# A change to a kernel

A Trainium2 kernel in raw Bass for eight cores. Each change is traced through the code before it is run; then its result is given, and at the end why.

## The inputs

From the reference program:

~~~python
kernel_name = 'mk_seq_preln_d1_jaxref_1024_e4e988'
~~~

The reference program's inputs, by name, type and shape, before any split over the cores:

~~~text
L0_attn_x: float32 [8, 2048, 1024]
L0_attn_Wq: float32 [1024, 1024]
L0_attn_bq: float32 [1024]
L0_attn_Wk: float32 [1024, 1024]
L0_attn_bk: float32 [1024]
L0_attn_Wv: float32 [1024, 1024]
L0_attn_bv: float32 [1024]
L0_attn_Wo: float32 [1024, 1024]
L0_attn_bo: float32 [1024]
L0_attn_g1: float32 [1024]
L0_attn_be1: float32 [1024]
L0_attn_W1: float32 [1024, 4096]
L0_attn_b1: float32 [4096]
L0_attn_W2: float32 [4096, 1024]
L0_attn_b2: float32 [1024]
L0_attn_g2: float32 [1024]
L0_attn_be2: float32 [1024]
L0_ffn_fast_b: float32 [16, 16]
L0_ffn_w_fc: float32 [4096, 1024]
L0_ffn_w_proj: float32 [1024, 4096]
L0_ffn_u: float32 [4096, 16]
L0_ffn_v: float32 [16, 1024]
L0_ffn_gate: float32 []
~~~

## The kernel

This version passes the check below. Parts that the changes do not touch are left out, as marked.

~~~python
import contextlib
import numpy as np
import concourse.bass as bass
import concourse.mybir as mybir
from concourse.bass_utils import run_bass_kernel_spmd
F32 = mybir.dt.float32
BF16 = mybir.dt.bfloat16
AF = mybir.ActivationFunctionType
ALU = mybir.AluOpType
AX = mybir.AxisListType
S, D, FF, NH, HD = 2048, 1024, 4096, 16, 64
ND, NF, NT = D // 128, FF // 128, S // 128
# ... lines 13 to 18 left out
SLABS = []
for _s in range(NT):
    SLABS += [("w1", 2 * _s, _s), ("w1", 2 * _s + 1, _s)]
    if 1 <= _s <= ND:
        SLABS.append(("wq", _s - 1, _s))
N_LOOP1 = len(SLABS)
for _s in range(2 * NT):
    SLABS.append(("w2", _s, NT + _s))
WQ_LAST = max(n for n, sl in enumerate(SLABS) if sl[0] == "wq")
def slab_buf(n):
    return n % 2 if n < N_LOOP1 else 0
def slab_turn(n):
    return sum(1 for m in range(n + 1) if slab_buf(m) == slab_buf(n))
def out_index(n):
    return sum(1 for sl in SLABS[:n] if sl[0] != "wq")
STAGES = []
for _kind, _g in [("W1", 0), ("W2", 0), ("W1", 1), ("W2", 1), ("FC", 0), ("PJ", 0),
                  ("W1", 2), ("W2", 2), ("FC", 1), ("PJ", 1), ("W1", 3), ("W2", 3),
                  ("FC", 2), ("PJ", 2), ("FC", 3), ("PJ", 3)]:
    if _kind in ("W1", "FC"):
        STAGES.append((_kind, _g, 0, NF))
    else:
        for _h in range(2):
            STAGES.append((_kind, _g, _h, 16 if _kind == "W2" else 8))
RING0 = [sum(st[3] for st in STAGES[:k]) for k in range(len(STAGES) + 1)]
MAIN0 = [NF * sum(1 for st in STAGES[:k] if st[0] in ("W1", "FC")) for k in range(len(STAGES) + 1)]
HALF0 = [4 * sum(1 for st in STAGES[:k] if st[0] in ("W2", "PJ")) for k in range(len(STAGES) + 1)]
# ... lines 46 to 56 stand in the diff
    def __init__(self, eng, sem):
        self.eng, self.sem, self.n = eng, sem, 0
    def after(self, ins):
        ins.then_inc(self.sem, 1)
        self.n += 1
        self.eng.wait_ge(self.sem, self.n)
# ... lines 63 to 66 left out
    def need(self, n):
        self.eng.wait_ge(self.sem, n)
def build_program():
    nc = bass.Bass("TRN2", target_bir_lowering=False)
    def ext(name, shape):
        return nc.dram_tensor(name, shape, F32, kind="ExternalInput").ap()
# ... lines 73 to 86 left out
    w1s_d = nc.dram_tensor("w1s", [NF, 128, 2048], BF16).ap()
    w2s_d = nc.dram_tensor("w2s", [2, NF // 2, 128, 2, 2, 512], BF16).ap()
    fcs_d = nc.dram_tensor("fcs", [NF, 128, 1152], BF16).ap()
    pjs_d = nc.dram_tensor("pjs", [2, NF // 4, 128, 4, 512], BF16).ap()
    a_d = nc.dram_tensor("a_res", [S, D], F32).ap()
    x1_d = nc.dram_tensor("x1_res", [S, D], F32).ap()
# ... lines 93 to 95 left out
    with contextlib.ExitStack() as ctx:
        en = ctx.enter_context
        def sem(name):
            return en(nc.semaphore(name))
        T_t = en(nc.sbuf_tensor("T", [128, 16384], F32))
        H_t = en(nc.sbuf_tensor("H", [128, 16384], F32))
        R_t = en(nc.sbuf_tensor("R", [128, 19456], F32))
# ... lines 103 to 115 left out
        veps, rs = col[:, 263:264], col[:, 264:265]
        negone, gate_c, fsum, nthr = col[:, 265:266], col[:, 266:267], col[:, 268:272], col[:, 272:273]
        fadd = col[:, 273:274]
        bnh = col[:, 274:298]
# ... lines 120 to 125 stand in the diff
            return ps[:, b * 512:(b + 1) * 512]
        def bankb(b):
            return psb[:, b * 1024:(b + 1) * 1024]
        def R(o, n=1024):
# ... lines 130 to 140 left out
        ZHL = Rb(13312)
        QHL = [Rb(13312), Rb(18432)]
# ... lines 143 to 160 left out
        ZH = [Rb(8192 + 512 * t, 512) for t in range(4)]
        ZL = [Rb(10240 + 512 * t, 512) for t in range(4)]
# ... lines 163 to 175 left out
        ws_in = [sem("ws_in0"), sem("ws_in1")]
        ws_hi, ws_split = sem("ws_hi"), sem("ws_split")
        wo_out = [sem("wo_out0"), sem("wo_out1")]
        consts, idb_ok, vfb_mm, vfb_ok = sem("consts"), sem("idb_ok"), sem("vfb_mm"), sem("vfb_ok")
# ... lines 180 to 185 stand in the diff
            sem("kq_rn"), sem("kq_n"))
        q_hi, q_lo, bq_in, bq_ok = sem("q_hi"), sem("q_lo"), sem("bq_in"), sem("bq_ok")
        wof_in, m_mm, m_hi, m_lo = sem("wof_in"), sem("m_mm"), sem("m_hi"), sem("m_lo")
        ps_in, ps_abs = [sem("ps_in0"), sem("ps_in1")], sem("ps_abs")
        xo_in, xo_b, orow_in = [sem("xo_in0"), sem("xo_in1")], sem("xo_b"), sem("orow_in")
        o_mm, p_ev, a_var, a_rs, a_ok, a_hi, a_lo = (
            sem("o_mm"), sem("p_ev"), sem("a_var"), sem("a_rs"), sem("a_ok"), sem("a_hi"),
            sem("a_lo"))
        a_out = [sem("a_out0"), sem("a_out1")]
        ring_in = [sem(f"ring_in{j}") for j in range(NR)]
        pe_step, tmp_ok, hp, half_ev = sem("pe_step"), sem("tmp_ok"), sem("hp"), sem("half_ev")
# ... lines 197 to 206 left out
        y_out = [sem(f"y_out{j}") for j in range(3)]
        l_x_in, x1_out = [sem("l_x_in0"), sem("l_x_in1")], [sem("x1_out0"), sem("x1_out1")]
        l_xb, l_v1, l_rs1, l_x1, l_v2, l_rs2, l_z, l_zh, l_zl = (
            sem("l_xb"), sem("l_v1"), sem("l_rs1"), sem("l_x1"), sem("l_v2"), sem("l_rs2"),
# ... lines 211 to 216 stand in the diff
                w1_part = min(done, NF // 2)
                eng.wait_ge(wo_out[b], 16 * w1_part + 32 * (done - w1_part))
        def wait_all_slabs(eng):
            for b in range(2):
                eng.wait_ge(wo_out[b], 16 * (NF // 2) + 32 * (NF // 2))
        PIECES = []
        for k, (kind, g, h, _) in enumerate(STAGES):
            if kind in ("W2", "PJ"):
                PIECES += [(kind, g, h, t) for t in range(4)]
        def y_stores_before(q, b):
            return sum(1 for j in range(q) if j % 3 == b and PIECES[j][0] == "PJ")
        def prog_sync(sy):
            def load_x(s):
                sy.dma_start(out=XS, in_=x_d[s * 128:(s + 1) * 128, :]).then_inc(x_in, 16)
            def load_slab(n):
                kind, i, _ = SLABS[n]
                if kind == "w1":
                    src = w1t_d[i].rearrange("p k f -> p (k f)")
                elif kind == "wq":
                    src = wq_d[i * 128:(i + 1) * 128, :]
                else:
                    src = w2_d[i * 128:(i + 1) * 128, :]
                sy.dma_start(out=WST[slab_buf(n)], in_=src).then_inc(ws_in[slab_buf(n)], 16)
            def store_slab(n):
                kind, i, _ = SLABS[n]
                o = out_index(n)
                sy.wait_ge(ws_split, n + 1)
                if kind == "w1":
                    sy.dma_start(out=w1s_d[i], in_=WOUT[o % 2]).then_inc(wo_out[o % 2], 16)
                elif kind == "w2":
                    w3 = WOUT[o % 2].rearrange("p (l c) -> p l c", l=2)
                    for h in range(2):
# ... lines 249 to 262 stand in the diff
                    sy.wait_ge(pw_split, m - 3)
                w = wv_d if m < ND else wk_d
                sy.dma_start(out=PST[m % 4], in_=w[(m % ND) * 128:(m % ND + 1) * 128, :]
                             ).then_inc(pw_in[m % 4], 16)
                if m == 5:
                    sy.dma_start(out=BV, in_=row("bv")).then_inc(bias_in, 16)
                    sy.dma_start(out=BK, in_=row("bk")).then_inc(bias_in, 16)
# ... lines 270 to 285 stand in the diff
            for k in range(ND):
                sy.dma_start(out=Wo[:, k * 1024:(k + 1) * 1024],
                             in_=wo_d[k * 128:(k + 1) * 128, :]).then_inc(wof_in, 16)
            def load_pj_stats(m):
# ... lines 290 to 293 left out
                             in_=wpj_d[j * 128:(j + 1) * 128, q * 512:(q + 1) * 512]
                             ).then_inc(ps_in[m % 2], 16)
            sy.wait_ge(kv_mm, NT)
            load_pj_stats(0)
# ... lines 298 to 303 stand in the diff
                if s == 12:
                    sy.wait_ge(m_mm, 2 * ND)
# ... lines 306 to 311 stand in the diff
            for k, (kind, g, h, ns) in enumerate(STAGES):
                for i in range(ns):
                    ring_src.append((kind, h, i))
            def load_ring(n):
                kind, h, i = ring_src[n]
                b = n % NR
                if kind == "W1":
                    src, dst = w1s_d[i], RINGb[b]
                elif kind == "W2":
                    src, dst = w2s_d[h, i].rearrange("p a l c -> p (a l c)"), RINGb[b]
                elif kind == "FC":
                    src, dst = fcs_d[i], RINGb[b][:, 0:1152]
                else:
                    src, dst = pjs_d[h, i].rearrange("p a c -> p (a c)"), RINGb[b]
                sy.dma_start(out=dst, in_=src).then_inc(ring_in[b], 16)
            sy.wait_ge(kq_mm, 4 * NT)
            sy.dma_start(out=G2, in_=row("g2")).then_inc(frow_in, 16)
# ... lines 329 to 339 stand in the diff
                                 in_=thr_pj, allow_slow_non_contiguous=True).then_inc(scr_out, 16)
                if s == 6:
                    sy.wait_ge(scr_out, 16)
                    sy.dma_start(out=SCROW, in_=scr_d.unsqueeze(0).partition_broadcast(128)
# ... lines 344 to 364 left out
            def store_pj(m):
                sy.wait_ge(pj_ot, m + 1)
                j, q = m // 4, m % 4
                for e in range(2):
                    sy.dma_start(out=pjs_d[j // 4, 2 * q + e, :, :,
# ... lines 370 to 377 stand in the diff
                    n = RING0[k] + i
                    if n + NR < RING0[-1]:
                        nk = ring_src[n + NR][0]
                        if nk == "W2" and n + NR == RING0[1]:
# ... lines 382 to 389 left out
                        sy.wait_ge(pe_step, n + 1)
                        load_ring(n + NR)
                    if k == 0:
                        if i + 2 < NF:
# ... lines 394 to 400 stand in the diff
                            store_fc(i - 1)
                    if k in (1, 2):
                        m = i if k == 1 else 16 + i
                        if m == 0:
# ... lines 405 to 407 left out
                                         in_=u_d.rearrange("(i p) r -> i p r", p=128)
                                         .transpose([1, 0, 2])).then_inc(u_in, 16)
                        if m + 2 < 32:
# ... lines 411 to 416 stand in the diff
                        if i % 4 == 3:
                            qd = i // 4
                            sy.wait_ge(u_ev, qd + 1)
# ... lines 420 to 423 left out
        def prog_pe(t):
            def transposes(j, src, b_hi=4, b_lo=5):
                hi, lo = src
                if j:
                    t.wait_ge(te_hi, j)
                for c in range(ND):
                    ins = t.transpose(bankb(b_hi)[:, c * 128:(c + 1) * 128],
                                      hi[:, c * 128:(c + 1) * 128], ident_b[:])
                ins.then_inc(tr_hi, 1)
                if j:
                    t.wait_ge(te_lo, j)
                for c in range(ND):
                    ins = t.transpose(bankb(b_lo)[:, c * 128:(c + 1) * 128],
                                      lo[:, c * 128:(c + 1) * 128], ident_b[:])
                ins.then_inc(tr_lo, 1)
            def both(buf):
                return buf[:, 0:1024], buf[:, 1024:2048]
            def project(s, b, j, wh, wl):
                ts = slice(s * 128, (s + 1) * 128)
                cols = slice(j * 512, (j + 1) * 512)
                for pi, (l, w) in enumerate(((0, wh), (1, wh), (0, wl))):
                    for k in range(ND):
                        ins = t.matmul(bank(b), T4[:, l, k, ts], wslab(w, k)[:, cols],
# ... lines 447 to 463 left out
            t.wait_ge(z_hi, 1)
            t.wait_ge(z_lo, 1)
            transposes(0, both(ZHL))
            t.wait_ge(pw_split, ND)
            t.wait_ge(consts, 1)
            for b in (6, 7):
# ... lines 470 to 487 stand in the diff
                for j in range(2):
                    if s:
                        t.wait_ge(kq_ev, 2 * (s - 1) + j + 1)
                    project(s, 2 + j, j, wk_h, wk_l).then_inc(kq_mm, 1)
            t.wait_ge(ws_split, WQ_LAST + 1)
            for s in range(NT):
                for j in range(2):
                    if s == 0:
                        t.wait_ge(v_ev, 2 * (NT - 1) + j + 1)
                    else:
                        t.wait_ge(kq_ev, 2 * NT + 2 * (s - 2) + j + 1)
# ... lines 499 to 508 stand in the diff
                        t.wait_ge(kvt_ok, 1)
                        t.wait_ge(wof_in, 16 * ND)
                    for j in range(2):
                        if p:
                            t.wait_ge(m_lo, 2 * (p - 1) + j + 1)
                        t.matmul(bank(6 + j), KVT[:, p * 128:(p + 1) * 128],
                                 Wo[:, p * 1024 + j * 512:p * 1024 + (j + 1) * 512],
# ... lines 516 to 536 stand in the diff
                for i in range(ns):
                    n = RING0[k] + i
                    slot = RINGb[n % NR]
                    if kind in ("W1", "FC"):
                        w = MAIN0[k] + i
                        b = base + i % 3
                        if i >= 3:
                            t.wait_ge(tmp_ok, w - 2)
                        elif k == 0:
                            t.wait_ge(p_ev, 2 * (NT - 2) + i + 1)
                        else:
                            t.wait_ge(half_ev, HALF0[k - 2] + i + 1)
                            if k - 1 in T2_STAGE:
                                t.wait_ge(t2_ok, T2_STAGE[k - 1] + 1)
# ... lines 551 to 559 stand in the diff
                                for c in range(ND):
                                    o = wl * 1024 + c * 128
                                    ins = t.matmul(bank(b), slot[:, o:o + 128],
                                                   T4[:, l, c, gcols],
                                                   start=(pi == 0 and c == 0),
                                                   stop=(pi == 2 and c == ND - 1))
                        else:
                            for l in range(2):
                                for c in range(ND):
                                    t.matmul(bank(b), slot[:, c * 128:(c + 1) * 128],
                                             T4[:, l, c, gcols], start=(l == 0 and c == 0),
# ... lines 571 to 574 left out
                    else:
                        t.wait_ge(ring_in[n % NR], 16 * (n // NR + 1))
                        per = 2 if kind == "W2" else 4
                        for e in range(per):
                            hi_i = i * per + e
                            if h == 0:
                                t.wait_ge(hp, MAIN0[k - 1] + hi_i + 1)
                            for tt in range(4):
                                if hi_i == 0:
                                    if h == 1:
                                        if tt == 0:
# ... lines 586 to 601 stand in the diff
                                        t.wait_ge(half_ev, HALF0[k - 2] + tt + 1)
                                b = base + tt
                                tk = slice(tt * 128, (tt + 1) * 128)
                                st_, sp_ = hi_i == 0, hi_i == NF - 1
                                hh, hl = h_pair(hi_i, 0)[:, tk], h_pair(hi_i, 1)[:, tk]
                                if kind == "W2":
# ... lines 608 to 611 left out
                                    ins = t.matmul(bank(b), hh, wl, start=False, stop=sp_)
                                else:
                                    wh = slot[:, e * 512:(e + 1) * 512]
# ... lines 615 to 625 stand in the diff
                                t.wait_ge(fc_tern, m + 1)
                                if m >= 2:
                                    t.wait_ge(fc_ot, m - 1)
# ... lines 629 to 633 left out
                    if k in (1, 2):
                        m0 = i if k == 1 else 16 + i
                        for m in ([m0 - 1] if i < 15 else [m0 - 1, m0]):
                            if m >= 0 and not (k == 2 and i == 0):
# ... lines 638 to 641 left out
                                if m in (0, 1):
                                    t.wait_ge(tmp_ok, MAIN0[1])
# ... lines 644 to 650 left out
                    if k == 3 and i % 4 == 2:
# ... lines 652 to 655 left out
                        else:
                            t.wait_ge(half_ev, HALF0[1] + 4)
                        for ii in range(4):
# ... lines 659 to 676 stand in the diff
                                ins = t.matmul(bank(other)[0:32, :], vfb[:, c * 32:(c + 1) * 32],
                                               T4[:, l, c, zc], start=(l == 0 and c == 0),
                                               stop=(l == 1 and c == ND - 1))
                        ins.then_inc(t2_mm, 1)
        def prog_act(a):
            st = Steps(a, act_own)
            def t_lo(j, s, b=5):
                a.wait_ge(tr_lo, j + 1)
                a.copy(T4[:, 1, :, s * 128:(s + 1) * 128],
                       bankb(b).rearrange("p (c t) -> p c t", c=ND)).then_inc(te_lo, 1)
            def z_affine(s):
                a.wait_ge(z_rs, s + 1)
# ... lines 689 to 696 stand in the diff
                w = wv_h if m < ND else wk_h
                a.copy(wslab(w, m % ND), PST[m % 4]).then_inc(pw_hi, 1)
            def slab_hi(n):
                kind, i, _ = SLABS[n]
# ... lines 701 to 710 left out
            def slabs_of(tile):
                for n, sl in enumerate(SLABS):
                    if sl[2] == tile:
                        slab_hi(n)
# ... lines 715 to 726 left out
            t_lo(0, 0)
# ... lines 728 to 731 left out
                p_hi(m)
            a.wait_ge(consts, 1)
            for s in range(NT):
# ... lines 735 to 742 stand in the diff
                if s == 0:
                    a.wait_ge(vfb_ok, 1)
                a.activation(Eb, Kb, AF.Exp, bias=negone).then_inc(kq_exp, 1)
                for n in slabs[2:]:
# ... lines 747 to 751 left out
                a.activation(PJST[m % 2], PJST[m % 2], AF.Abs, accum_out=pj_sum[:, m:m + 1]
                             ).then_inc(ps_abs, 1)
            for s in range(NT):
# ... lines 755 to 762 stand in the diff
                pj_abs(4 * s + 1)
                if 4 <= s < 4 + ND:
                    p = s - 4
                    if p == 0:
                        a.wait_ge(kv_mm, NT)
                    for j in range(2):
                        a.wait_ge(m_mm, 2 * p + j + 1)
# ... lines 770 to 789 stand in the diff
                if i == 0:
                    a.wait_ge(a_out[0], 16 * (NT // 2))
                else:
# ... lines 793 to 812 left out
            for k, (kind, g, h, ns) in enumerate(STAGES):
                base, other = 4 * (k % 2), 4 * ((k + 1) % 2)
                if k == 0:
                    fc_scale(0)
                for i in range(ns):
                    if kind in ("W1", "FC"):
                        w = MAIN0[k] + i
                        src = bank(base + i % 3)
                        a.wait_ge(pe_step, RING0[k] + i + 1)
                        if kind == "W1":
                            if w >= 2:
                                a.wait_ge(hp, w - 1)
                            a.activation(TMP[w % 2], src, AF.Gelu, bias=b1c[:, i:i + 1]
                                         ).then_inc(tmp_ok, 1)
                        else:
                            a.wait_ge(tmp_ok, w)
                            st.after(a.activation(RTMP, src, AF.Relu, scale=scn_fc[:, i:i + 1]))
                            a.wait_ge(hp, w - 1)
                            a.activation(TMP[w % 2], RTMP, AF.Square).then_inc(tmp_ok, 1)
                    if k == 0:
                        if i + 1 < NF:
# ... lines 834 to 842 stand in the diff
                        m0 = i if k == 1 else 16 + i
                        for m in ([m0 - 1] if i < 15 else [m0 - 1, m0]):
                            if m >= 0 and not (k == 2 and i == 0):
# ... lines 846 to 850 left out
                            a.wait_ge(ut_out, 16 * qd)
                        a.copy(UT[0:96, :], bankb(7)[0:96, 0:512]).then_inc(u_ev, 1)
                    if k in LN_STAGE and i % 8 == 5:
# ... lines 854 to 864 stand in the diff
                v.wait_ge(tr_hi, j + 1)
                v.tensor_copy(T4[:, 0, :, s * 128:(s + 1) * 128],
                              bankb(b).rearrange("p (c t) -> p c t", c=ND)).then_inc(te_hi, 1)
# ... lines 868 to 874 left out
            def z_low(s):
                v.wait_ge(z_hi, s + 1)
                v.tensor_tensor(ZHL[:, 1024:2048], XS, ZHL[:, 0:1024], ALU.subtract
                                ).then_inc(z_lo, 1)
# ... lines 879 to 883 left out
            def slab_lo(n):
                kind, i, _ = SLABS[n]
# ... lines 886 to 892 left out
            def slabs_of(tile):
                for n, sl in enumerate(SLABS):
                    if sl[2] == tile:
                        slab_lo(n)
# ... lines 897 to 920 left out
            t_hi(0, 0)
# ... lines 922 to 935 left out
            for s in range(NT):
# ... lines 937 to 939 left out
                    cols = slice(j * 512, (j + 1) * 512)
                    v.wait_ge(v_mm, 2 * s + j + 1)
                    v.tensor_tensor(Vb[:, cols], bank(j), BV[:, cols], ALU.add).then_inc(v_ev, 1)
# ... lines 943 to 950 stand in the diff
                    cols = slice(j * 512, (j + 1) * 512)
                    if j == 1 and s + 2 < NT:
                        z_low(s + 2)
# ... lines 954 to 957 left out
                for n in slabs[2:]:
# ... lines 959 to 961 left out
            def q_low(s):
                v.wait_ge(q_hi, s + 1)
                v.tensor_tensor(QHL[s % 2][:, 1024:2048], QN, QHL[s % 2][:, 0:1024], ALU.subtract
                                ).then_inc(q_lo, 1)
            v.wait_ge(bq_in, 16)
            st.after(v.tensor_scalar(BQ, BQ, 1.0, None, ALU.add))
            for s in range(NT):
# ... lines 969 to 974 left out
                slabs_of(NT + s)
                elu_u(NT + s, Qb)
                if s == 1:
                    v.wait_ge(kv_mm, NT)
                    v.memset(KVT, 0.0).then_inc(kvt_ok, 1)
                if s == 2:
                    v.wait_ge(kvt_ok, 1)
                    for p in range(ND):
                        src = bank(6 + p // 4)[:, (p % 4) * 128:(p % 4 + 1) * 128]
                        for e in range(2):
                            r = slice(64 * e, 64 * e + 64)
                            st.after(v.tensor_scalar(KVT[r, p * 128 + 64 * e:p * 128 + 64 * e + 64],
# ... lines 987 to 994 stand in the diff
                if 4 <= s < 4 + ND:
                    p = s - 4
                    for j in range(2):
# ... lines 998 to 1001 left out
                if s:
                    v.wait_ge(q_lo, s)
                else:
                    v.wait_ge(ws_split, N_LOOP1)
                elu_n(NT + s, QN, Qb)
            def a_low(s):
                v.wait_ge(a_hi, s + 1)
                v.tensor_tensor(QHL[s % 2][:, 1024:2048], PO[s % 2], QHL[s % 2][:, 0:1024],
                                ALU.subtract).then_inc(a_lo, 1)
# ... lines 1011 to 1017 left out
            for s in range(NT):
                P = PO[s % 2]
                v.wait_ge(xo_b, s + 1)
                if s >= 2:
                    v.wait_ge(a_out[s % 2], 16 * (s // 2))
                    v.wait_ge(a_lo, s - 1)
# ... lines 1024 to 1034 left out
                if s:
                    a_low(s - 1)
                pg = st.mark(v.scalar_tensor_tensor(P, P, mv[:, 0:1], G1, ALU.subtract, ALU.mult))
                st.need(pg)
# ... lines 1039 to 1046 stand in the diff
                    v.wait_ge(ps_abs, 64)
                    st.after(v.reduce_sum(sc_pj, pj_sum.rearrange("p (j q) -> p j q", q=8),
                                          axis=AX.X))
                    st.after(v.tensor_scalar(sc_pj, sc_pj, INV_FF, 1e-5, ALU.mult, ALU.max))
# ... lines 1051 to 1056 left out
            def fc_ternary(i):
# ... lines 1058 to 1063 left out
                elif i == 0:
# ... lines 1065 to 1075 left out
                ternary(PJ2[m % 2], sc_pj[:, m // 4:m // 4 + 1], TERN[m % 2], pj_tern)
            def w2_half(k, t):
                kind, g, h, ns = STAGES[k]
                q = HALF0[k] + t
# ... lines 1080 to 1085 stand in the diff
                st.after(v.tensor_tensor(dst, dst, B2[:, h * 512:(h + 1) * 512], ALU.add))
                return v.bn_stats(bnh[:, 6 * t:6 * t + 6] if h == 0 else bn6[:, 6:12], dst)
            def pj_half(k, t):
                kind, g, h, ns = STAGES[k]
# ... lines 1090 to 1096 left out
            def ln_step(k, i):
                g, t, part = LN_STAGE[k], i // 8, i % 8
                lt = 4 * g + t
# ... lines 1100 to 1106 left out
                elif part == 1:
# ... lines 1108 to 1111 left out
                elif part == 2:
                    v.wait_ge(l_rs1, lt + 1)
                    v.wait_ge(l_xb, lt + 1)
# ... lines 1115 to 1118 left out
                    v.wait_ge(l_x1, 2 * lt + 2)
# ... lines 1120 to 1123 left out
                elif part == 4:
                    v.wait_ge(l_rs2, lt + 1)
                    if lt:
                        v.wait_ge(l_zh, lt)
                    v.tensor_scalar(ZT, X, mv2[:, 0:1], rs, ALU.subtract, ALU.mult
                                    ).then_inc(l_z, 1)
                elif part == 6:
                    v.wait_ge(l_zh, lt + 1)
                    v.wait_ge(l_z, lt + 1)
                    v.tensor_tensor(ZL[t], ZT, ZH[t], ALU.subtract).then_inc(l_zl, 1)
# ... lines 1134 to 1153 left out
            for k, (kind, g, h, ns) in enumerate(STAGES):
                other = 4 * ((k + 1) % 2)
                if kind in ("W2", "PJ") and h == 1:
                    for tt in range(4):
                        if kind == "W2":
                            st.after(w2_half(k - 1, tt))
                        else:
                            if tt == 0 and k == stage_of("PJ", 0, 1):
                                v.wait_ge(scr_in, 16)
                            pj_half(k - 1, tt)
# ... lines 1164 to 1172 stand in the diff
                        pj_half(k - 1, i // 2)
                    if k in LN_STAGE:
                        if k == 3 and i == 0:
                            for b in range(2):
                                v.wait_ge(pjs_out[b], 32 * 16)
                        ln_step(k, i)
                        if k == 3 and i == 0:
# ... lines 1180 to 1190 stand in the diff
                        st.after(v.tensor_copy(T2[64:96, :], bank(other)[0:32, :]))
                        v.tensor_tensor(T2[32:64, :], bank(other)[0:32, :], T2[0:32, :],
                                        ALU.subtract).then_inc(t2_ok, 1)
                    if kind in ("W1", "FC"):
                        w = MAIN0[k] + i
                        v.wait_ge(tmp_ok, w + 1)
# ... lines 1197 to 1199 left out
            for tt in range(4):
                pj_half(len(STAGES) - 1, tt)
        def prog_pool(gp):
# ... lines 1203 to 1229 left out
            def load_piece(q):
                kind, g, h, t = PIECES[q]
                if q >= 3:
                    if PIECES[q - 3][0] == "W2":
# ... lines 1234 to 1236 left out
                lt = 4 * g + t
                rows = slice(lt * 128, (lt + 1) * 128)
                if kind == "W2":
                    src = a_d
                else:
                    src = x1_d
                    gp.wait_ge(x1_out[lt % 2], 16 * (lt // 2 + 1))
                gp.dma_start(out=PIECE[q % 3], in_=src[rows, h * 512:(h + 1) * 512]
                             ).then_inc(pc_in[q % 3], 16)
            def store_y(q):
                kind, g, h, t = PIECES[q]
                lt = 4 * g + t
                gp.wait_ge(half_ev, q + 1)
                gp.dma_start(out=y_d[lt * 128:(lt + 1) * 128, h * 512:(h + 1) * 512],
                             in_=PIECE[q % 3]).then_inc(y_out[q % 3], 16)
            def load_x2(lt):
                if lt >= 2:
                    gp.wait_ge(x1_out[lt % 2], 16 * (lt // 2))
                    gp.wait_ge(l_z, lt - 1)
                gp.dma_start(out=X2[lt % 2], in_=x_d[lt * 128:(lt + 1) * 128, :]
                             ).then_inc(l_x_in[lt % 2], 16)
            def ln_tile(lt):
                gp.wait_ge(l_x_in[lt % 2], 16 * (lt // 2 + 1))
                gp.tensor_tensor(X2[lt % 2], X2[lt % 2], BE2, ALU.add).then_inc(l_xb, 1)
                gp.wait_ge(l_v1, lt + 1)
                gp.tensor_tensor(rs, veps, half_pow[:, 0:1], ALU.pow).then_inc(l_rs1, 1)
                gp.wait_ge(l_x1, 2 * lt + 2)
                gp.dma_start(out=x1_d[lt * 128:(lt + 1) * 128, :], in_=X2[lt % 2]
                             ).then_inc(x1_out[lt % 2], 16)
                gp.wait_ge(l_v2, lt + 1)
# ... lines 1267 to 1273 left out
            for k, (kind, g, h, ns) in enumerate(STAGES):
                if kind == "W2" and h == 1:
# ... lines 1276 to 1282 left out
                if k in LN_STAGE:
                    for t in range(4):
                        lt = 4 * LN_STAGE[k] + t
                        if lt >= 1 and lt + 1 < NT and lt + 1 >= 2:
                            load_x2(lt + 1)
                        q = HALF0[k - 1] + t
                        load_piece(q + 3)
                        ln_tile(lt)
# ... lines 1291 to 1346 left out
~~~

## The check

Each version is built for the chip and then run in the instruction-level simulator with its race detector on. The run must end, and the outputs must be finite and agree with the reference within bounds. A version can fail by a data race, a semaphore race, a deadlock, NaN or inf, wrong values, a read of memory that it has not written, or a refusal by the build. The simulator fills memory that was never written with NaN and refuses most reads of bytes that still belong to an earlier tile.

## Change 1, to the kernel above

~~~diff
--- before.py
+++ after.py
@@ -46,11 +46,8 @@
 def stage_of(kind, g, h=0):
     return next(k for k, st in enumerate(STAGES) if st[:3] == (kind, g, h))
 LN_STAGE = {stage_of("W2", g, 1) + 1: g for g in range(G)}
-ZT_STAGE = {k + 1: g for k, g in LN_STAGE.items()}
 T2_STAGE = {k + 2: g for k, g in LN_STAGE.items()}
 YEV_STAGE = {stage_of("PJ", g, 1) + 1: g for g in range(G)}
-def zt_slot(kind, t):
-    return 2 * t + 2 if kind == "W2" else t + 1
 def t2_slot(kind):
     return 6 if kind == "W2" else 3
 class Steps:
@@ -120,6 +117,7 @@
         thr_pj = col[:, 298:306]
         mv2 = col[:, 306:308]
         T4 = T_t[:].bitcast(BF16).rearrange("p (l c t) -> p l c t", l=2, c=ND)
+        T16 = T_t[:].bitcast(BF16).rearrange("p (m t) -> p m t", m=2 * ND)
         Hb = H_t[:].bitcast(BF16)
         psb = ps[:].bitcast(BF16)
         def bank(b):
@@ -180,6 +178,7 @@
         z_var, z_rs, z_f, z_hi, z_lo = (sem("z_var"), sem("z_rs"), sem("z_f"), sem("z_hi"),
                                         sem("z_lo"))
         tr_hi, tr_lo, te_hi, te_lo = sem("tr_hi"), sem("tr_lo"), sem("te_hi"), sem("te_lo")
+        td = [sem("td0"), sem("td1")]
         v_mm, v_ev, kv_mm, kvt_ok = sem("v_mm"), sem("v_ev"), sem("kv_mm"), sem("kvt_ok")
         kq_mm, kq_ev, kq_exp, kq_u, kq_sq, kq_ss, kq_rn, kq_n = (
             sem("kq_mm"), sem("kq_ev"), sem("kq_exp"), sem("kq_u"), sem("kq_sq"), sem("kq_ss"),
@@ -211,6 +210,13 @@
             sem("l_z"), sem("l_zh"), sem("l_zl"))
         t2_mm, t2_ok = sem("t2_mm"), sem("t2_ok")
         dve_own, act_own, pool_own = sem("dve_own"), sem("act_own"), sem("pool_own")
+        def td_count(j):
+            return sum(16 if m < 3 * NT else 32 for m in range(2 - j % 2, j + 1, 2))
+        def wait_tile(eng, j):
+            eng.wait_ge(td[j % 2], td_count(j))
+        def wait_group(eng, j):
+            wait_tile(eng, j - 1)
+            wait_tile(eng, j)
         def wait_slab_out(eng, o):
             b, done = o % 2, o // 2
             if done:
@@ -249,14 +255,23 @@
                         sy.dma_start(out=w2s_d[h, i // 2, :, i % 2],
                                      in_=w3[:, :, h * 512:(h + 1) * 512]
                                      ).then_inc(wo_out[o % 2], 16)
+            def next_slab(n):
+                store_slab(n)
+                if n + 2 <= N_LOOP1:
+                    load_slab(n + 2)
+                elif N_LOOP1 <= n < len(SLABS) - 1:
+                    load_slab(n + 1)
             def slabs_of(tile):
                 for n, sl in enumerate(SLABS):
                     if sl[2] == tile:
-                        store_slab(n)
-                        if n + 2 <= N_LOOP1:
-                            load_slab(n + 2)
-                        elif N_LOOP1 <= n < len(SLABS) - 1:
-                            load_slab(n + 1)
+                        next_slab(n)
+            def transpose_tile(j, src, ready, count):
+                if j >= 3:
+                    wait_tile(sy, j - 2)
+                sy.wait_ge(ready, count)
+                c0 = (j % NT) * 128
+                sy.dma_start(out=T16[:, :, c0:c0 + 128], in_=src, transpose=True
+                             ).then_inc(td[j % 2], 16)
             load_x(0)
             for m in range(2 * ND):
                 if m >= 4:
@@ -270,16 +285,22 @@
                 if m == 8:
                     sy.wait_ge(z_lo, 1)
                     load_x(1)
+            sy.wait_ge(z_lo, 2)
+            transpose_tile(1, ZHL, z_lo, 2)
+            load_x(2)
             sy.wait_ge(pw_split, 2 * ND)
             load_slab(0)
             load_slab(1)
-            sy.wait_ge(z_lo, 2)
-            load_x(2)
-            for s in range(NT):
-                slabs_of(s)
+            for s in range(NT):
+                slabs = [n for n, sl in enumerate(SLABS) if sl[2] == s]
+                for n in slabs[:2]:
+                    next_slab(n)
+                if s + 2 < NT:
+                    transpose_tile(s + 2, ZHL, z_lo, s + 3)
                 if s + 3 < NT:
-                    sy.wait_ge(z_lo, s + 3)
                     load_x(s + 3)
+                for n in slabs[2:]:
+                    next_slab(n)
             sy.wait_ge(kq_ev, 2 * NT)
             sy.dma_start(out=BQ, in_=row("bq")).then_inc(bq_in, 16)
             sy.wait_ge(kq_mm, 2 * NT)
@@ -298,6 +319,8 @@
             load_pj_stats(1)
             for s in range(NT):
                 slabs_of(NT + s)
+                if s:
+                    transpose_tile(NT + s - 1, QHL[(s - 1) % 2], q_lo, s)
                 for m in range(4 * s + 2, 4 * s + 6):
                     if m < 64:
                         load_pj_stats(m)
@@ -306,6 +329,7 @@
                     for nm, dst in (("bo", BO), ("g1", G1), ("be1", BE1)):
                         sy.dma_start(out=dst, in_=row(nm)).then_inc(orow_in, 16)
                     sy.dma_start(out=XO[0], in_=x_d[0:128, :]).then_inc(xo_in[0], 16)
+            transpose_tile(2 * NT - 1, QHL[1], q_lo, NT)
             sy.wait_ge(kq_n, 4 * NT)
             sy.dma_start(out=XO[1], in_=x_d[128:256, :]).then_inc(xo_in[1], 16)
             ring_src = []
@@ -329,11 +353,13 @@
             sy.dma_start(out=BE2, in_=row("be2")).then_inc(frow_in, 16)
             sy.dma_start(out=B2, in_=row("b2")).then_inc(frow_in, 16)
             for s in range(NT):
-                slabs_of(2 * NT + s)
                 if s + 2 < NT:
                     sy.wait_ge(p_ev, 2 * (s + 1))
                     sy.dma_start(out=XO[s % 2], in_=x_d[(s + 2) * 128:(s + 3) * 128, :]
                                  ).then_inc(xo_in[s % 2], 16)
+                if s:
+                    transpose_tile(2 * NT + s - 1, QHL[(s - 1) % 2], a_lo, s)
+                slabs_of(2 * NT + s)
                 if s == 3:
                     sy.wait_ge(spj_ok, 1)
                     sy.dma_start(out=scr_d.rearrange("(j p) -> j p", p=128).transpose([1, 0]),
@@ -370,8 +396,8 @@
                                            (j % 4) * 128:(j % 4 + 1) * 128],
                                  in_=OUTT[m % 2][:, e * 512:(e + 1) * 512]
                                  .rearrange("p (a c) -> p a c", a=4)).then_inc(pjs_out[m % 2], 16)
+            transpose_tile(3 * NT - 1, QHL[1], a_lo, NT)
             load_fc(0)
-            sy.wait_ge(q_lo, NT)
             load_fc(1)
             for k, (kind, g, h, ns) in enumerate(STAGES):
                 for i in range(ns):
@@ -394,7 +420,7 @@
                             load_fc(i + 2)
                         if i == 10:
                             sy.wait_ge(p_ev, 2 * NT)
-                            sy.wait_ge(tr_lo, 3 * NT)
+                            wait_tile(sy, 3 * NT - 1)
                             load_pj(0)
                             load_pj(1)
                         if i:
@@ -411,6 +437,15 @@
                             load_pj(m + 2)
                         if m:
                             store_pj(m - 1)
+                    if k in LN_STAGE and i % 8 == 7:
+                        tt = i // 8
+                        j = 3 * NT + 4 * LN_STAGE[k] + tt
+                        wait_tile(sy, j - 2)
+                        sy.wait_ge(l_zl, j - 3 * NT + 1)
+                        c0 = (j % NT) * 128
+                        for l, z in enumerate((ZH[tt], ZL[tt])):
+                            sy.dma_start(out=T4[:, l, :, c0:c0 + 128], in_=z, transpose=True
+                                         ).then_inc(td[j % 2], 16)
                     if k == 3:
                         if i == 0:
                             store_pj(31)
@@ -470,18 +505,17 @@
                 t.matmul(bank(b), zeros_b[:], wv_h[:, 0:512], start=True, stop=False,
                          skip_group_check=True)
             for s in range(NT):
-                t.wait_ge(te_hi, s + 1)
-                t.wait_ge(te_lo, s + 1)
+                if s:
+                    wait_tile(t, s)
+                else:
+                    t.wait_ge(te_hi, 1)
+                    t.wait_ge(te_lo, 1)
                 for j in range(2):
                     if s:
                         t.wait_ge(v_ev, 2 * (s - 1) + j + 1)
                     project(s, j, j, wv_h, wv_l).then_inc(v_mm, 1)
                 if s:
                     kv_product(s - 1)
-                if s + 1 < NT:
-                    t.wait_ge(z_hi, s + 2)
-                    t.wait_ge(z_lo, s + 2)
-                    transposes(s + 1, both(ZHL))
                 if s == 0:
                     t.wait_ge(pw_split, 2 * ND)
                     t.wait_ge(vfb_ok, 1)
@@ -499,10 +533,6 @@
                     project(s, 2 * (s % 2) + j, j, wq_h, wq_l).then_inc(kq_mm, 1)
                 if s == 0:
                     kv_product(NT - 1)
-                if s >= 2:
-                    t.wait_ge(q_hi, s - 1)
-                    t.wait_ge(q_lo, s - 1)
-                    transposes(NT + s - 2, both(QHL[s % 2]))
                 if 4 <= s < 4 + ND:
                     p = s - 4
                     if p == 0:
@@ -516,21 +546,13 @@
                                  start=True, stop=True).then_inc(m_mm, 1)
             t.wait_ge(m_lo, 2 * ND)
             for s in range(NT):
-                t.wait_ge(te_hi, NT + s + 1)
-                t.wait_ge(te_lo, NT + s + 1)
+                wait_tile(t, NT + s)
                 for j in range(2):
                     if s < 2:
                         t.wait_ge(kq_ev, 2 * NT + 2 * (NT - 2 + s) + j + 1)
                     else:
                         t.wait_ge(p_ev, 2 * (s - 2) + j + 1)
                     project(s, 2 * (s % 2) + j, j, M_h, M_l).then_inc(o_mm, 1)
-                if s < 2:
-                    t.wait_ge(q_hi, NT - 2 + s + 1)
-                    t.wait_ge(q_lo, NT - 2 + s + 1)
-                else:
-                    t.wait_ge(a_hi, s - 1)
-                    t.wait_ge(a_lo, s - 1)
-                transposes(2 * NT + s - 2, both(QHL[s % 2]))
             for k, (kind, g, h, ns) in enumerate(STAGES):
                 base, other = 4 * (k % 2), 4 * ((k + 1) % 2)
                 gcols = slice(g * GS, (g + 1) * GS)
@@ -551,9 +573,7 @@
                             if k == 3 and i < 2:
                                 t.wait_ge(pj_ot, 31 + (1 if i else 0))
                         if i == 0:
-                            j_last = 2 * NT + 4 * g + 4 if kind == "W1" else 3 * NT + 4 * g + 4
-                            t.wait_ge(te_hi, j_last)
-                            t.wait_ge(te_lo, j_last)
+                            wait_group(t, (2 * NT if kind == "W1" else 3 * NT) + 4 * g + 3)
                         t.wait_ge(ring_in[n % NR], 16 * (n // NR + 1))
                         if kind == "W1":
                             for pi, (wl, l) in enumerate(((0, 0), (0, 1), (1, 0))):
@@ -586,16 +606,9 @@
                                             t.wait_ge(tmp_ok, MAIN0[k])
                                         if tt == 2 and k == 2:
                                             t.wait_ge(pj_ot, 16)
-                                        if tt == 2 and k - 1 in ZT_STAGE:
-                                            zg = ZT_STAGE[k - 1]
-                                            t.wait_ge(te_hi, 3 * NT + 4 * zg + 4)
-                                            t.wait_ge(te_lo, 3 * NT + 4 * zg + 4)
                                         if tt == 3 and k == 5:
                                             t.wait_ge(u_ev, 8)
                                     elif k == 1:
-                                        if tt == 0:
-                                            t.wait_ge(te_hi, 3 * NT)
-                                            t.wait_ge(te_lo, 3 * NT)
                                         if tt == 2:
                                             t.wait_ge(fc_ot, NF)
                                     elif k >= 3:
@@ -615,11 +628,6 @@
                                     t.matmul(bank(b), hh, wh, start=st_, stop=False)
                                     ins = t.matmul(bank(b), hl, wh, start=False, stop=sp_)
                         ins.then_inc(pe_step, 1)
-                    if k == 0 and i in (2, 4):
-                        s = NT - 2 + i // 2 - 1
-                        t.wait_ge(a_hi, s + 1)
-                        t.wait_ge(a_lo, s + 1)
-                        transposes(2 * NT + s, both(QHL[s % 2]))
                     if k == 0:
                         for m in ([i - 1] if i < NF - 1 else [i - 1, i]):
                             if m >= 0:
@@ -659,18 +667,10 @@
                             ins = t.transpose(bankb(7)[0:96, ii * 128:(ii + 1) * 128],
                                               UST[:, ii * 96:(ii + 1) * 96], ident_b[:])
                         ins.then_inc(u_tr, 1)
-                    if k in ZT_STAGE:
-                        zg = ZT_STAGE[k]
-                        for tt in range(4):
-                            if i == zt_slot(kind, tt):
-                                if tt == 0:
-                                    t.wait_ge(tmp_ok, MAIN0[k])
-                                t.wait_ge(l_zl, 4 * zg + tt + 1)
-                                transposes(3 * NT + 4 * zg + tt, (ZH[tt], ZL[tt]),
-                                           other + 2, other + 3)
                     if k in T2_STAGE and i == t2_slot(kind):
                         zg = T2_STAGE[k]
                         t.wait_ge(half_ev, HALF0[k - 1] + 1)
+                        wait_group(t, 3 * NT + 4 * zg + 3)
                         zc = slice(zg * GS, (zg + 1) * GS)
                         for l in range(2):
                             for c in range(ND):
@@ -689,8 +689,10 @@
                 a.activation(XS, XS, AF.Identity, bias=nmr0[:, s:s + 1], scale=rstd0[:, s:s + 1]
                              ).then_inc(z_f, 1)
                 a.wait_ge(z_f, s + 1)
-                if s:
-                    a.wait_ge(tr_lo, s)
+                if s == 1:
+                    a.wait_ge(tr_lo, 1)
+                elif s:
+                    wait_tile(a, s - 1)
                 a.copy(ZHL[:, 0:1024], XS).then_inc(z_hi, 1)
             def p_hi(m):
                 a.wait_ge(pw_in[m % 4], 16 * (m // 4 + 1))
@@ -735,8 +737,6 @@
                 slabs = [n for n, sl in enumerate(SLABS) if sl[2] == s]
                 for n in slabs[:2]:
                     slab_hi(n)
-                if s + 1 < NT:
-                    t_lo(s + 1, s + 1)
                 if s + 2 < NT:
                     z_affine(s + 2)
                 a.wait_ge(kq_ev, 2 * (s + 1))
@@ -755,8 +755,6 @@
                 slabs_of(NT + s)
                 a.wait_ge(kq_ev, 2 * NT + 2 * (s + 1))
                 a.activation(Eb, Qb, AF.Exp, bias=negone).then_inc(kq_exp, 1)
-                if s >= 2:
-                    t_lo(NT + s - 2, s - 2)
                 a.wait_ge(kq_u, NT + s + 1)
                 a.activation(Eb, Qb, AF.Square, bias=negone).then_inc(kq_sq, 1)
                 pj_abs(4 * s)
@@ -770,20 +768,17 @@
                         a.copy(wslab(M_h, p)[:, j * 512:(j + 1) * 512], bank(6 + j)
                                ).then_inc(m_hi, 1)
                 a.wait_ge(kq_n, 2 * (NT + s + 1))
-                if s < 2:
-                    a.wait_ge(tr_lo, NT)
+                if s != 1:
+                    wait_tile(a, NT - 1 if s == 0 else NT + s - 2)
+                else:
                     a.wait_ge(v_ev, 2 * NT)
-                else:
-                    a.wait_ge(tr_lo, NT + s - 1)
                 a.copy(QHL[s % 2][:, 0:1024], QN).then_inc(q_hi, 1)
                 pj_abs(4 * s + 2)
                 pj_abs(4 * s + 3)
             for s in range(NT):
                 slabs_of(2 * NT + s)
-                j = 2 * NT + s - 2
-                t_lo(j, j % NT)
                 a.wait_ge(a_ok, s + 1)
-                a.wait_ge(tr_lo, 2 * NT + s - 1)
+                wait_tile(a, 2 * NT + s - 2)
                 a.copy(QHL[s % 2][:, 0:1024], PO[s % 2]).then_inc(a_hi, 1)
             def fc_scale(i):
                 a.wait_ge(fs_in[i % 2], 16 * (i // 2 + 1))
@@ -834,9 +829,6 @@
                             fc_scale(i + 1)
                         if i:
                             fc_out(i - 1)
-                        if i in (2, 4):
-                            j = 3 * NT - 2 + i // 2 - 1
-                            t_lo(j, j % NT)
                         if i == NF - 1:
                             fc_out(i)
                     if k in (1, 2):
@@ -854,11 +846,6 @@
                         lt = 4 * LN_STAGE[k] + i // 8
                         a.wait_ge(l_z, lt + 1)
                         a.copy(ZH[i // 8], ZT).then_inc(l_zh, 1)
-                    if k in ZT_STAGE:
-                        for tt in range(4):
-                            if i == zt_slot(kind, tt):
-                                lt = 4 * ZT_STAGE[k] + tt
-                                t_lo(3 * NT + lt, lt, other + 3)
         def prog_dve(v):
             st = Steps(v, dve_own)
             def t_hi(j, s, b=4):
@@ -943,8 +930,6 @@
                 slabs = [n for n, sl in enumerate(SLABS) if sl[2] == s]
                 for n in slabs[:2]:
                     slab_lo(n)
-                if s + 1 < NT:
-                    t_hi(s + 1, s + 1)
                 if s + 2 < NT:
                     z_stats(s + 2)
                 for j in range(2):
@@ -987,8 +972,6 @@
                                                      src[r, 64 * e:64 * e + 64], 0.125, None,
                                                      ALU.mult))
                     v.memset(mv2, 0.0).then_inc(kvt_ok, 1)
-                if s >= 2:
-                    t_hi(NT + s - 2, s - 2)
                 elu_ss(NT + s)
                 if s:
                     q_low(s - 1)
@@ -1039,8 +1022,6 @@
                 v.wait_ge(a_rs, s + 1)
                 v.scalar_tensor_tensor(P, P, rs, BE1, ALU.mult, ALU.add).then_inc(a_ok, 1)
                 slabs_of(2 * NT + s)
-                j = 2 * NT + s - 2
-                t_hi(j, j % NT)
                 if s + 1 < NT:
                     x_scaled(s + 1)
                 if s == 1:
@@ -1080,6 +1061,8 @@
                 dst = (PH0 if h == 0 else PH1)[t]
                 v.wait_ge(pe_step, RING0[k] + ns)
                 v.wait_ge(pc_in[q % 3], 16 * (q // 3 + 1))
+                if g:
+                    wait_tile(v, 3 * NT + 4 * (g - 1) + t)
                 v.tensor_tensor(dst, bank(4 * (k % 2) + t), PIECE[q % 3], ALU.add
                                 ).then_inc(half_ev, 1)
                 v.wait_ge(half_ev, q + 1)
@@ -1164,9 +1147,6 @@
                 for i in range(ns):
                     if k == 0:
                         fc_ternary(i)
-                        if i in (2, 4):
-                            j = 3 * NT - 2 + i // 2 - 1
-                            t_hi(j, j % NT)
                     if k in (1, 2):
                         pj_ternary(i if k == 1 else 16 + i)
                     if k in YEV_STAGE and i in (0, 2, 4, 6):
@@ -1180,11 +1160,6 @@
                             v.memset(UT[96:128, :], 0.0)
                         if k == 3 and i % 4 == 1:
                             u_stack(i // 4)
-                    if k in ZT_STAGE:
-                        for tt in range(4):
-                            if i == zt_slot(kind, tt):
-                                lt = 4 * ZT_STAGE[k] + tt
-                                t_hi(3 * NT + lt, lt, other + 2)
                     if k in T2_STAGE and i == t2_slot(kind):
                         v.wait_ge(t2_mm, T2_STAGE[k] + 1)
                         st.after(v.tensor_copy(T2[0:32, :], bank(other)[0:32, :]))
~~~

### Trace

1. Hunks in order.
 - Header: `ZT_STAGE` and `zt_slot` go.
 - `T16` is added, a 16-block bf16 view of T, along with `td[0..1]`, `td_count`, `wait_tile` and `wait_group`.
 - SP: `next_slab` and `transpose_tile` are added. Tile 1 is transposed before the slabs, tiles 2..15 in loop one, 16..31 in the Q loop, 32..47 in the output loop, and 48..63 in the LN stages with two DMAs each. The `q_lo` wait before `load_fc(1)` goes, and the wait before `load_pj` changes.
 - PE: every transpose call but tile 0 goes; waits move to `td`.
 - ACT and DVE: the `t_lo`/`t_hi` calls go, the ZHL/QHL reuse waits move to `td`, and `w2_half` gains a wait.

2. Counts. `range(2 - j % 2, j + 1, 2)` gives 1,3,5.. for odd j and 2,4,6.. for even j, so tile 0, still done by PE, is left out. `td_count(1)`=16, `td_count(2)`=16, `td_count(15)`=128, `td_count(47)`=384, `td_count(46)`=368, `td_count(48)`=400, `td_count(63)`=640. The increments are one DMA of 16 up to tile 47 and two of 16 from tile 48. They agree.

3. Can a wait on `td` be met by a later tile's early engine increments? The Trainium skill's DMA page warns of this when two DMAs share a semaphore. `if j >= 3: wait_tile(sy, j - 2)` keeps one tile per parity in flight, and the LN code has the same wait. The two LN DMAs of a tile are awaited only at their common total of 32. Closed.

4. Crossbar streams. Two descriptor streams that both transpose can corrupt each other, says the same page. Every DMA transpose shown is issued by `sy`, so there is one stream.

5. Operands. The source `ZHL` is [128, 2048] bf16, and the destination `T16[:, :, c0:c0+128]` is [128, 16, 128]. Block m=8l+c equals T4's (l,c), so the placement matches `T4[:, l, k, ts]`. In the LN, [128, 1024] goes to [128, 8, 128]. The dtype is 2 bytes, the partitions are a multiple of 16, the destination is SBUF, and c0 is 256 bytes times a whole number. HWDGE issues it. The skill does not say whether the builder takes a three-dimensional destination; that remains a risk.

6. ZHL reuse. ACT writes hi(s) after `tr_lo` 1 for s=1, and otherwise after `wait_tile(a, s - 1)`. DVE's lo(s) follows `z_hi`. The DMA waits `z_lo`, which follows `z_hi`. Closed for s=1, 2 and 15.

7. QHL reuse. `QHL[0]` is ZHL's address 13312: s=0 waits tile 15, and tile 14 was awaited before ZHL's last write. s=1 is the buffer at 18432, which no tile has read yet; it keeps `v_ev`. s≥2 waits tile 16+s-2, the same parity and the same buffer. The output loop waits tile 32+s-2: tile 30 for s=0, 31 for s=1, 45 for s=15. Each matches the buffer.

8. T4 overwritten. Tile 16+s is written after `q_lo` s+1, which follows the evacuation of Q projection s, after PE's V and K reads. Tile 32+s follows `a_lo` s+1, hence output projection s. Tile 48+4g+t follows `l_zl`, hence W2 and W1 of group g. Closed. Tile 1 now goes out before `pw_split` 16; tile 0 already spreads through all 16 blocks of T at that time, so staging there is implausible.

9. Can loop one deadlock on SP? At s=0, `next_slab(0)` and `(1)` wait on DVE's splits of slabs already loaded, then load slabs 2 and 3. `transpose_tile(2)` needs `z_lo` 3, from DVE's iteration 0. That needs `load_x(2)`, issued before the loop, and ACT's `z_affine(2)`, which needs tile 1, also issued. At s=1, slabs 2 and 3 come first, then tile 3, and then slab 4, which DVE splits after `z_low(3)`. SP's order equals DVE's. At s=13, tile 15 is the last. No cycle.

10. Q loop. At s, SP stores slab 40+s, loads the next, then waits `q_lo` s. DVE reaches `q_low(s-1)` after `elu_ss(16+s)`; ACT needs statistics up to 4s+1 there, loaded in SP's iteration s-1. Items 4s+2 and 4s+3 are needed only after `q_hi(s)`, which needs tile 16+s-2, issued in iteration s-1. No cycle. The tail waits `q_lo` 16, which also covers the removed wait before `load_fc(1)`.

11. Output loop. At s, SP waits `p_ev`, then `a_lo` s, which DVE gives before `slabs_of(32+s)`; SP stores that slab afterwards. The slab was loaded in iteration s-1. It proceeds. The tail waits `a_lo` 16 before `load_fc(0)`; DVE's final `a_low(15)` is in lines not shown, as are the operations around it.

12. LN stages. At k=3, i=7, SP has already loaded ring n+NR, then waits `l_zl` 1, given by DVE at i=6. ACT's copy is at i=5. At i=31 the tile is 51. The UT store at i=7 comes later, but ACT's copy at that quarter needs only the store of i=3. No cycle. In `w2_half`, g≥1 waits tile 48+4(g-1)+t before its write, which protects the earlier ZH/ZL; it was issued a stage or more before.

13. PSUM. The removed transposes held `other+2` and `other+3`; the tt==2 waits for them go too. For h==1, `tmp_ok` MAIN0[k] still covers the W1/FC banks. T2 at stages 5, 8, 14 and 20 keeps `half_ev` and gains `wait_group`, which covers both parities. Closed.

14. `load_pj` waits only tile 47, where `tr_lo` 48 covered 46 and 47. Do those buffers touch `QHL[0]`, tile 46's source? Tile 46 is on `td[0]`, first awaited later. Completion is not FIFO per issuing engine, says the DMA page. PJ's two pieces take [128,1024] fp32 each, the size of one QHL buffer, but the buffers' addresses are in lines left out. The code elsewhere separates the two QHL buffers with care (step 7), so an overlap with `QHL[0]` is not shown.

15. Weighing. No printed line yields a cycle, a wrong count or an unordered pair. The riskiest new accesses are the rewrite of T4 by queued DMAs and the rewrite of QHL behind them, closed by `wait_tile(sy, j - 2)`, the ready counts and ACT's per-buffer waits. What remains is tile 46 against `load_pj`, and the builder's view of the destination shape. A pass is the likelier forecast.

Verdict before the run: it passes the check (chance of passing: 62 in 100).

### Result

The version failed with a data race.

~~~text
RaceCondition: Single-core race (core 0)
READ(R) without proper synchronization with prior op WRITE(R) which is DVE instruction #309, but this READ is only synchronized with DVE instructions through #306.
Prior Instruction I-20426 : DVE TensorScalarPtr out=[dt.float32@R_set+14336:[[19456, 64], [1, 64]]] in=[dt.float32@ps_set+3072:[[4096, 64], [1, 64]], 0.125] op0=AluOpType.mult reverse0=False op1=AluOpType.bypass reverse1=False apply_transpose=False is_tensor_scalar_addr=False is_scalar_tensor_tensor=False is_tensor_tensor_scan=False negate_second_output=False  update:S[dve_own]++1
Current Instruction I-3986 :  PE Matmult out=[dt.float32@ps_set+3072:[[4096, 128], [1, 512]]] in=[dt.float32@H_set:[[16384, 128], [1, 512]], dt.float32@R_set+14336:[[19456, 128], [1, 128]]] start_tensor_calc=True stop_tensor_calc=True tile_size=(128, 128) tile_position=(0, 0)  update:S[m_mm]++1
~~~

## Trying a fix

The message: PE I-3986, the M matmul for p = 0, reads KVT (R_set+14336) without being ordered after DVE #309, I-20426, the scaled copy of `bank(6)` into it. DVE raises `kvt_ok` twice: at s == 1 after zeroing KVT, at s == 2 after the 16 copies. PE waits `t.wait_ge(kvt_ok, 1)`, the zeroing only. Before the change, `transposes(NT + s - 2, both(QHL[s % 2]))` at s = 4 waited `te_hi` 18, raised by DVE at s == 3, after the copies. Deleting that call with the `q_hi` and `q_lo` waits before it removed the order. PE must wait for count 2, at the reader, which also protects DVE's read of bank 6. `tr_lo` 3 * NT covered tiles 46 and 47, its replacement before `load_pj(0)` names only 47; an overlap with `QHL[0]` is likely, so both are awaited.

~~~diff
--- before.py
+++ after.py
@@ -421,5 +421,5 @@
                         if i == 10:
                             sy.wait_ge(p_ev, 2 * NT)
-                            wait_tile(sy, 3 * NT - 1)
+                            wait_group(sy, 3 * NT - 1)
                             load_pj(0)
                             load_pj(1)
@@ -537,5 +537,5 @@
                     p = s - 4
                     if p == 0:
-                        t.wait_ge(kvt_ok, 1)
+                        t.wait_ge(kvt_ok, 2)
                         t.wait_ge(wof_in, 16 * ND)
                     for j in range(2):
~~~

Each KVT copy is awaited through `dve_own` before the second `kvt_ok` increment, so count 2 covers all 16 writes and the reads of banks 6 and 7. DVE raises it at s == 2 without needing any M product, so no cycle forms. Tile 46 is issued before `load_fc(0)`, and its count 368 is reachable. The remaining risk is another order, in left-out lines, that the removed transposes carried. A pass is likelier than not. Chance of passing: 77 in 100.

The patched version passed the check.

The pass confirms that `kvt_ok` 2 cures the reported race; the patched version was not run on a chip. The change is kept whole. `wait_group(sy, 3 * NT - 1)` also holds `load_pj(0)` for tile 46, so it can give up an overlap. No run tested that hunk alone, and its ground, "an overlap with `QHL[0]` is likely", was a guess at left-out addresses.

## Why change 1 failed

The rule that decides the case, from the Trainium skill's overview, is that engines order only through semaphores. Besides `te_hi`, PE at s = 4 had `t.wait_ge(q_lo, s - 1)`, count 3, which DVE's `q_low(2)` gives in its s = 3 pass, after the copies; change 1 deleted both waits. A run on a chip can be harmed: a stale KVT, or a PE write meeting a DVE read in one bank, which the PSUM page calls a collision.

The trace in hindsight. No step visited the Q loop's KVT product. Step 1 recorded that "every transpose call but tile 0 goes", yet step 13 weighed only the stage transposes' banks, and steps 7, 8 and 10 followed QHL, T4 and progress. Step 1's "waits move to `td`" was false of that loop: no `td` wait took the place of PE's `q_hi` and `q_lo` waits there. Step 13's "The removed transposes held `other+2` and `other+3`" was true only of tiles 48 to 63; the other removed ones used banks 4 and 5, the defaults of `transposes`.

It was assumed that the waits removed from PE's Q loop protected only the transposes. Listing what `q_lo` and `te_hi` also ordered, then matching the remaining `kvt_ok` wait with the two increments, would have shown the gap. Step 15's "No printed line yields a cycle, a wrong count or an unordered pair" was therefore false.

The counts in step 2 hold. Step 14's doubt, tile 46 against `load_pj`, was not what the check reported. The patched version adds a wait for that tile, but its pass does not show that the buffers overlap.

To carry over. When a change deletes a block with its waits, list everything later on that engine that those waits also ordered; then check each remaining wait's count against which increment of its semaphore actually follows the write it must cover.
